# Causal grouped-query attention with linear bias, then a routed expert layer

A Trainium2 kernel in raw Bass, and a series of changes to it. Each change is traced through the code, then its result is given.

The kernel runs one transformer layer in five engine programs ordered by explicit semaphores. Queries and keys are projected, split into bf16 parts and reloaded by SP as rows of `Q6` and `K6`; for each of eight units TensorE computes row-maximum tiles, which VectorE reduces, and score tiles in three PSUM banks, which ScalarE exponentiates into `probs`. Each group of four score tiles is weighted with `Vs` by `weigh`, after GpSimd has zeroed the later keys of the group's diagonal tile, which every group but the last has; threshold rows in `Q6` and `K6` add a large penalty to later keys beyond each 32-row boundary. Initial credits on `s_exp`, `s_pv`, `s_yev` and `s_yst` let the pipelines start, and each later count frees a slot or bank. The second half normalises the rows, runs a shared expert, scatters rows by expert through `xs_d`, and adds and normalises the routed result.

## The inputs

The reference program's inputs, by name, type and shape:

~~~text
L0_attn_x: float32 [2, 1024, 256]
L0_attn_Wq: float32 [256, 256]
L0_attn_Wk: float32 [256, 64]
L0_attn_Wv: float32 [256, 64]
L0_attn_Wo: float32 [256, 256]
L0_ffn_router_w: float32 [8, 256]
L0_ffn_gate_up_proj: float32 [8, 256, 1024]
L0_ffn_down_proj: float32 [8, 512, 256]
L0_ffn_shared_gate_w: float32 [256, 512]
L0_ffn_shared_up_w: float32 [256, 512]
L0_ffn_shared_down_w: float32 [512, 256]
~~~

## The kernel

This version passes the check below. Parts that the changes do not touch are left out, as marked.

~~~python
import concourse.bass as bass
from concourse import mybir
from contextlib import ExitStack
F32 = mybir.dt.float32
BF16 = mybir.dt.bfloat16
I32 = mybir.dt.int32
ALU = mybir.AluOpType
ACT = mybir.ActivationFunctionType
AX = mybir.AxisListType
P = 128
B, T, C = 2, 1024, 256
NTOK = B * T
NH, NG, D = 16, 4, 16
HG = NH // NG
NU = B * NG
E, H, I = 8, 256, 512
KC = C // P
NT = NTOK // P
CH = 512
NCH = NTOK // CH
TPC = CH // P
FC = I // P
NQ = T // P
M_ROWS, AL_ROWS = 3, 4
ROW0 = M_ROWS + AL_ROWS
Q_PART = (0, 0, 0, 1, 1, 2)
K_PART = (0, 1, 2, 0, 1, 0)
K_RUNS = ((0, 3), (3, 2), (5, 1))
TH0 = ROW0 + D * len(Q_PART)
SUBS = 32
TH = NQ * (P // SUBS - 1)
KROWS = TH0 + TH
assert KROWS <= P
SCALE = float(D) ** -0.5
EPS = 1e-5
MT = NTOK // P + E - 1
NZ = 4
VW = D + 1
VP = 32
STEP = 3
LOOPS = (NU - 2) // STEP
assert LOOPS * STEP == NU - 2
CF_ID, CF_SEL, CF_IOTA, CF_LE, CF_THR = 0, 128, 256, 264, 328
CF_J = CF_THR + NT
CF_TOK = CF_J + MT
CF_N = CF_TOK + NT
CB_ID, CB_MQK, CB_TRI, CB_ONE = 0, 128, 256, 384
CB_N = 512
def row_max_tiles():
    tiles = []
    for qi in range(NQ):
        w = min(qi + 1, 4) * P
        heads = [[0, 1, 2, 3]] if qi == 0 else [[0, 1], [2], [3]] if qi == 1 else [[h] for h in range(HG)]
        tiles += [(qi, hs[0], len(hs), 0, w, False) for hs in heads]
        if qi >= 4:
            w = (qi - 3) * P
            per = max(1, 4 * P // w) if w != 3 * P else 1
            tiles += [(qi, h, per, 4 * P, w, True) for h in range(0, HG, per)]
    return tiles
def prob_group(s):
    tiles = []
    for j in range(4):
        if s <= j:
            tiles.append((j, 0, j, s, s == 0, s == j))
        else:
            qi, i, at = NQ - 1 - j, s - j - 1, NQ - 2 - 2 * j
            kb = i if i < at else qi if i == at else i - 1
            tiles.append((j, 1, qi, kb, i == 0, s == GROUPS - 1))
    return sorted(tiles, key=lambda tile: tile[2] != tile[3])
def first_tiles(n):
    lots, i = len(JOBS) - FIRST_A, n - FIRST_A
    return range(i * (NA - 1) // lots, (i + 1) * (NA - 1) // lots)
JOBS = [(c, k) for c in (0, 1) for k in (0, 2)] + [(0, 1), (1, 1)] + [(c, k) for c in (2, 3) for k in (0, 2)] + [
    (2, 1), (3, 1)]
NJ = len(JOBS)
UNIT0_JOBS = 4
FIRST_A = 8
A_TILES = row_max_tiles()
NA = len(A_TILES) + 1
GROUPS = 9
SB = 3
LEAD, AHEAD = 2, 14
LONG, SHORT = "SMSMSMWMSM", "SMSMSMWMS"
ORDER = (SHORT, LONG) * 4 + (SHORT,)
assert NA % 2 == 0 and GROUPS % STEP == 0 and sum(o.count("M") for o in ORDER) == NA
def max_index(u, t, last=False):
    if t == NA - 1:
        return u * NA + NA - 1 if last else (u + 1) * NA + LEAD - 1
    if isinstance(u, int) and u == 0:
        return t
    return u * NA + (t - 1 if t < LEAD else t)
def max_stream(u):
    own = [(u, t) for t in range(NA - 1)]
    if u == 0:
        return own
    return own[:LEAD] + [(u - 1, NA - 1)] + own[LEAD:] + ([(u, NA - 1)] if u == NU - 1 else [])
def layer(nc, x_d, xT_d, wq_d, wk_d, wv_d, wo_d, rt_d, gu_d, dn_d, sg_d, su_d, sd_d, cf_d, cb_d, al_d, one_d, zero_d, thq_d, thk_d,
          out_d):
    with ExitStack() as ctx:
        def sb(name, shape, dt=F32):
            return ctx.enter_context(nc.sbuf_tensor(name, shape, dt))
        def sem(name):
            return ctx.enter_context(nc.semaphore(name))
        qparts_d = nc.dram_tensor("qparts", [3, NU * HG * D, T], BF16, kind="Internal").ap()
        kparts_d = nc.dram_tensor("kparts", [3, NU * D, T], BF16, kind="Internal").ap()
        yT_d = nc.dram_tensor("yT", [2, 4, VP, B * NH, P], F32, kind="Internal").ap()
        rden_d = nc.dram_tensor("rden", [B, 2, 4, NH, P], F32, kind="Internal").ap()
        xs_d = nc.dram_tensor("xs", [MT * P, C + 1], F32, kind="Internal").ap()
        acc_d = nc.dram_tensor("acc", [NTOK + NZ, C], F32, kind="Internal").ap()
        ps = ctx.enter_context(nc.psum_tensor("ps", [P, 8, 512], F32))
        wgu = sb("wgu", [P, E * KC * 2 * I])
        qk_or_dn = sb("qk_or_dn", [P, E * FC * H])
        qk16 = qk_or_dn[:, :].bitcast(BF16)
        Q6 = [qk16[:, i * HG * T:(i + 1) * HG * T].rearrange("p (h t) -> p h t", h=HG) for i in range(STEP)]
        k_at = STEP * HG * T
        K6 = [qk16[:, k_at + i * T:k_at + (i + 1) * T] for i in range(STEP)]
        wdn = qk_or_dn
# ... lines 118 to 176 left out
        slot = sb("slot", [P, NT], I32)
        after = sb("after", [P, MT, E])
        etf = sb("etf", [P, MT])
        et = sb("et", [P, MT], I32)
        tok = sb("tok", [P, MT], I32)
        zst = [sb(f"zst{i}", [P, 6]) for i in range(NZ)]
        zmv = [sb(f"zmv{i}", [P, 2]) for i in range(NZ)]
        zrs = [sb(f"zrs{i}", [P, 1]) for i in range(NZ)]
        idf = cf[:, CF_ID:CF_ID + P]
        sel = cf[0:NH, CF_SEL:CF_SEL + P]
        def hidden_part(c, f):
            return hT0 if f == 0 and c % 2 else hT[:, f, :]
        id16 = cb[:, CB_ID:CB_ID + P]
        mask_qk = cb[:, CB_MQK:CB_MQK + P]
        tri = cb[:, CB_TRI:CB_TRI + P]
        ones = cb[:, CB_ONE:CB_ONE + P]
        s_wq, s_w0, s_x, s_wo, s_wsh, s_wgu, s_wdn = (
            sem(n) for n in ("s_wq", "s_w0", "s_x", "s_wo", "s_wsh", "s_wgu", "s_wdn"))
        s_xT = [sem(f"s_xT{i}") for i in range(NCH)]
        s_prj, s_ph, s_pr, s_pm, s_pl, s_vT, s_vps, s_vev = (
            sem(n) for n in ("s_prj", "s_ph", "s_pr", "s_pm", "s_pl", "s_vT", "s_vps", "s_vev"))
        s_pw = [sem(f"s_pw{i}") for i in range(3)]
        s_one, s_seen = sem("s_one"), sem("s_seen")
        s_qk = [sem(f"s_qk{i}") for i in range(STEP)]
        s_vinit, s_vs = sem("s_vinit"), sem("s_vs")
        s_aps, s_amax, s_split, s_mparts, s_mrow = (
            sem(n) for n in ("s_aps", "s_amax", "s_split", "s_mparts", "s_mrow"))
        s_st, s_exp, s_mask, s_pv, s_yev = (sem(n) for n in ("s_st", "s_exp", "s_mask", "s_pv", "s_yev"))
        s_yst = [sem(f"s_yst{i}") for i in range(2)]
        s_den, s_rd, s_rds = sem("s_den"), sem("s_rd"), sem("s_rds")
        s_ch = [sem(f"s_ch{i}") for i in range(NCH)]
        s_rb, s_yn, s_op, s_res, s_bn, s_rstd, s_x1, s_tp, s_x1T, s_lg = (
            sem(n) for n in ("s_rb", "s_yn", "s_op", "s_res", "s_bn", "s_rstd", "s_x1", "s_tp", "s_x1T", "s_lg"))
        s_half = sem("s_half")
        s_zero, s_zf = sem("s_zero"), sem("s_zf")
        s_rt, s_oh, s_rank, s_ez, s_score, s_slot, s_xsc = (
            sem(n) for n in ("s_rt", "s_oh", "s_rank", "s_ez", "s_score", "s_slot", "s_xsc"))
        s_sc = sem("s_sc")
        s_g, s_u, s_sg, s_h, s_dn, s_acc = (sem(n) for n in ("s_g", "s_u", "s_sg", "s_h", "s_dn", "s_acc"))
        s_xs = [sem(f"s_xs{i}") for i in range(2)]
        s_et, s_ete, s_eg, s_eu, s_es, s_eh, s_eht, s_ehe, s_ed = (
            sem(n) for n in ("s_et", "s_ete", "s_eg", "s_eu", "s_es", "s_eh", "s_eht", "s_ehe", "s_ed"))
        s_accd, s_tok = (sem(n) for n in ("s_accd", "s_tok"))
        s_zin = [sem(f"s_zin{i}") for i in range(NZ)]
        s_z, s_zst, s_zmv, s_zrs, s_fin = (sem(n) for n in ("s_z", "s_zst", "s_zmv", "s_zrs", "s_fin"))
        s_out = [sem(f"s_out{i}") for i in range(NZ)]
        S_QK = 16 * (2 + len(Q_PART) + len(K_RUNS))
        def a_bank(u, t):
            if u == 0 and t < NA - 1:
                return t % 3
            return (0, 1, 7)[max_index(u, t, u == NU - 1) % 3]
        block = ctx.enter_context(nc.Block())
        @block.sync
        def _(sp):
            def wait_for(sem, value):
                sp.wait_ge(sem, value)
                sp.sem_inc(s_seen, 1)
            def load_unit(u, i):
                load_unit_head(u, i)
                load_unit_q(u, i)
                load_unit_k(u, i)
            def load_unit_head(u, i):
                sp.dma_start(Q6[i][0:M_ROWS, :, :].rearrange("p h t -> p (h t)"), zero_d).then_inc(s_qk[i], 16)
                sp.dma_start(K6[i][M_ROWS:ROW0, :], al_d[bass.ds(u * AL_ROWS, AL_ROWS), :]).then_inc(s_qk[i], 16)
            def load_unit_q(u, i):
                for s, part in enumerate(Q_PART):
                    r = ROW0 + s * D
                    sp.dma_start(Q6[i][r:r + D, :, :], qparts_d[part, bass.ds(u * HG * D, HG * D), :]
                                 .rearrange("(h d) t -> d h t", h=HG)).then_inc(s_qk[i], 16)
            def load_unit_k(u, i):
                for s, n in K_RUNS:
                    r = ROW0 + s * D
                    sp.dma_start(K6[i][r:r + n * D, :], kparts_d[0:n, bass.ds(u * D, D), :]).then_inc(s_qk[i], 16)
            def store_y(u, bank):
                wait_for(s_yev, u * 2 + (bank + 1 + 2))
                sp.dma_start(yT_d[bank].rearrange("j d h t -> (j d) h t")[:, bass.ds(u * HG, HG), :],
                             yU[:, bank, :].rearrange("p (h t) -> p h t", h=HG)).then_inc(s_yst[bank], 16)
            def max_rows(u, i, last=False):
                sp.wait_ge(s_amax, max_index(u, NA - 1, last) + 1)
                n = HG * NQ
                for p in range(3):
                    sp.dma_start(Q6[i][p:p + 1, :, :].rearrange("o h t -> o (h t)")
                                 .rearrange("o (a b) -> o a b", a=n),
                                 mrow[p * n:(p + 1) * n, :]).then_inc(s_mrow, 16)
            def load_den(b):
                sp.dma_start(den[:, b * P:(b + 1) * P],
                             yT_d[:, :, D, b * NH:(b + 1) * NH, :].rearrange("a j h t -> (a j) h t")
                             ).then_inc(s_den, 16)
            def store_rden(b):
                sp.wait_ge(s_rd, b + 1)
                sp.dma_start(rden_d[b].rearrange("a j h t -> (a j h) t"),
                             den[:, b * P:(b + 1) * P]).then_inc(s_rds, 16)
                sp.wait_ge(s_rds, 16 * (b + 1))
            def load_yT(c):
                b, n = c // 2, D // KC
                for kc in range(KC):
                    for j in range(TPC):
                        sp.dma_start(yTc[c % 3][:, kc, j * P:(j + 1) * P],
                                     yT_d[c % 2, j, kc * n:(kc + 1) * n, b * NH:(b + 1) * NH, :]
                                     ).then_inc(s_ch[c], 16)
            def load_rden(c):
                sp.dma_start(rdc[c % 2].rearrange("h (j t) -> h j t", j=TPC),
                             rden_d[c // 2, c % 2].rearrange("j h t -> h j t")).then_inc(s_ch[c], 16)
            def step(u, k, last=False, more=True):
                if more:
                    sp.wait_ge(s_pv, u * GROUPS + 3)
                    load_unit(u + 2, (k + 2) % STEP)
                store_y(u, 0)
                if not last:
                    max_rows(u + 1, (k + 1) % STEP, isinstance(u, int) and u == NU - 2)
                store_y(u, 1)
            def load_x(c):
                sp.dma_start(xTc[:, c], xT_d[:, c * CH:(c + 1) * CH].rearrange("(k p) t -> p k t", p=P)
                             ).then_inc(s_xT[c], 16)
            load_x(0)
            sp.dma_start(wq, wq_d.rearrange("(k p) n -> p k n", p=P)).then_inc(s_wq, 16)
            sp.dma_start(wkv[:, :, 0:NG * D], wk_d.rearrange("(k p) n -> p k n", p=P)).then_inc(s_w0, 16)
            sp.dma_start(wkv[:, :, NG * D:P], wv_d.rearrange("(k p) n -> p k n", p=P)).then_inc(s_w0, 16)
            load_x(1)
            sp.dma_start(cf[:], cf_d).then_inc(s_w0, 16)
            sp.dma_start(cb[:], cb_d).then_inc(s_w0, 16)
            load_x(2)
            load_x(3)
            for i in range(STEP):
                sp.dma_start(Q6[i][M_ROWS:ROW0, :, :].rearrange("p h t -> p (h t)"), one_d).then_inc(s_one, 16)
                sp.dma_start(K6[i][0:M_ROWS, :], one_d[0:M_ROWS, 0:T]).then_inc(s_one, 16)
                sp.dma_start(Q6[i][TH0:KROWS, :, :].rearrange("p h t -> p (h t)"), thq_d).then_inc(s_one, 16)
                sp.dma_start(K6[i][TH0:KROWS, :], thk_d).then_inc(s_one, 16)
            for n in range(NJ):
                sp.wait_ge(s_pl, n + 1)
                c, k = JOBS[n]
                b, col = c // 2, (c % 2) * CH
                if k < 2:
                    r, m, dst = b * NH * D + k * P, P, qparts_d
                else:
                    r, m, dst = b * NG * D, NG * D, kparts_d
                sp.dma_start(dst[:, r:r + m, col:col + CH].rearrange("a r t -> r a t"),
# ... lines 314 to 340 left out
            for i in range(2):
                sp.wait_ge(s_yst[i], 16 * (NU + 1))
            load_den(1)
            load_yT(2)
# ... lines 345 to 351 left out
            for e in range(E):
                sp.dma_start(wdn[:, e * FC * H:(e + 1) * FC * H].rearrange("p (f n) -> p f n", f=FC),
                             dn_d[e].rearrange("(f p) n -> p f n", p=P)).then_inc(s_wdn, 16)
            def load_tile(j, k):
                sp.dma_start(xs[k], xs_d[bass.ds(j * P, P), :]).then_inc(s_xs[k], 16)
            acc_t = acc_d[0:NTOK, :].rearrange("(n p) c -> p n c", p=P)
            for c in range(NCH):
# ... lines 359 to 365 left out
            for j in range(MT - 2):
                sp.wait_ge(s_tok, j + 1)
                load_tile(j + 2, j % 2)
            sp.wait_ge(s_zf, 48)
            sp.wait_ge(s_accd, 16 * NCH)
            for i in range(NZ):
                sp.wait_ge(s_out[i], 16 * ((MT + NZ - 1 - i) // NZ))
        @block.tensor
        def _(pe):
            pe.wait_ge(s_wq, 16)
            def job(n):
# ... lines 377 to 385 left out
                mm.then_inc(s_prj, 1)
            def values(c):
                pe.wait_ge(s_vT, c + 1)
                if c >= 1:
                    pe.wait_ge(s_vev, c)
                for t in range(TPC):
                    mm = pe.transpose(ps[:, 3, t * NG * D:(t + 1) * NG * D], vT[:, t * P:(t + 1) * P],
                                      cf[NG * D:P, CF_ID + NG * D:CF_ID + P])
                mm.then_inc(s_vps, 1)
            def max_tile(u, k, t):
# ... lines 396 to 399 left out
                if t == NA - 1:
                    pe.wait_ge(s_mparts, u + 1)
                    pe.transpose(ps[0:3 * HG * NQ, bank, 0:P // 2].bitcast(BF16),
                                 mparts[:, :, :].rearrange("p a b -> p (a b)"), id16).then_inc(s_aps, 1)
                    return
                qi, h0, nh, k0, w, _ = A_TILES[t]
                diag = qi * P - k0
                for i in range(nh):
                    q = Q6[k][0:KROWS, h0 + i, qi * P:(qi + 1) * P]
                    o = ps[:, bank, i * w:(i + 1) * w]
                    masked = diag < w
                    mm = pe.matmul(o, q, K6[k][0:KROWS, k0:k0 + w], start=True, stop=not masked)
                    if masked:
                        mm = pe.matmul(o[:, diag:diag + P], id16, mask_qk, start=False, stop=True)
                mm.then_inc(s_aps, 1)
            def score(u, s, p):
                k, i = u % STEP, u * (4 * GROUPS) + 4 * s + p
                _, _, qi, kb, _, _ = prob_group(s)[p]
                if s == 0 and p == 0:
                    pe.wait_ge(s_mrow, u * 48 + 48)
                    pe.wait_ge(s_vs, u + 1)
                pe.wait_ge(s_exp, i + 1)
                o = ps[:, 4 + i % SB, :]
                pe.matmul(o, K6[k][0:KROWS, kb * P:(kb + 1) * P], Q6[k][0:KROWS, :, qi * P:(qi + 1) * P],
                          start=True, stop=True).then_inc(s_st, 1)
            def weigh(u, s):
                pe.wait_ge(s_exp, u * (4 * GROUPS) + 4 * s + 4 + SB)
                if s <= 1:
                    pe.wait_ge(s_yev, u * 2 + s + 1)
                if s < GROUPS - 1:
                    pe.wait_ge(s_mask, u * (GROUPS - 1) + s + 1)
                for p, (j, bank, _, kb, begins, ends) in enumerate(prob_group(s)):
                    mm = pe.matmul(ps[32 * j:32 * j + VP, 2 + bank, :], Vs[:, u % STEP, kb, :],
                                   probs[:, 4 * (s % 3) + p, :], start=begins, stop=ends, skip_group_check=True)
                mm.then_inc(s_pv, 1)
            def some(todo, n):
                for v, t in todo[:n]:
                    if t == 0:
                        pe.wait_ge(s_qk[v % STEP], S_QK * (v // STEP + 1))
                    max_tile(v, v % STEP, t)
                del todo[:n]
            def step(u):
                todo = max_stream(u + 1)[AHEAD:] if u + 1 < NU else []
                if u + 2 < NU:
                    todo += max_stream(u + 2)[:AHEAD]
                for s in range(1, GROUPS + 1):
                    at = 0
                    for c in ORDER[s - 1]:
                        if c == "M":
                            some(todo, 1)
                        elif c == "W":
                            weigh(u, s - 1)
                        elif s < GROUPS or u + 1 < NU:
                            score(u + s // GROUPS, s % GROUPS, at)
                            at += 1
                assert not todo
            for n in range(NJ):
                if n == 1:
                    pe.wait_ge(s_w0, 16 * 4)
                job(n)
                if n and JOBS[n - 1][1] == 2:
                    values(JOBS[n - 1][0])
                if n == FIRST_A + 1:
                    pe.wait_ge(s_one, 64 * STEP)
                    pe.wait_ge(s_qk[0], S_QK)
                if n > FIRST_A:
                    for t in first_tiles(n - 1):
                        max_tile(0, 0, t)
            for t in first_tiles(NJ - 1):
                max_tile(0, 0, t)
            some(max_stream(1)[:AHEAD], AHEAD)
            for p in range(4):
                score(0, 0, p)
            for u in range(NU):
                step(u)
            def spread(c):
                pe.wait_ge(s_ch[c], 16 * (KC * TPC + 1))
                if c >= 2:
                    pe.wait_ge(s_yn, c - 1)
                pe.matmul(ps[:, c % 2, :], sel, rdc[c % 2], start=True, stop=True).then_inc(s_rb, 1)
            def project(c):
                pe.wait_ge(s_yn, c + 1)
# ... lines 482 to 506 left out
            def gate_up(n):
                c, f = n // FC, n % FC
                if n >= 2:
                    pe.wait_ge(s_h, n - 1)
                for w, bank, done in ((wsg, 0, s_g), (wsu, 1, s_u)):
                    for kc in range(KC):
                        mm = pe.matmul(ps[:, bank + 2 * (n % 2), :], w[:, kc, f * P:(f + 1) * P],
                                       x1T[:, kc, c * CH:(c + 1) * CH], start=kc == 0, stop=kc == KC - 1)
                    mm.then_inc(done, 1)
            def down(c):
                pe.wait_ge(s_h, FC * (c + 1))
                for t in range(TPC):
                    n = c * TPC + t
                    if n >= 2:
                        pe.wait_ge(s_acc, n - 1)
                    for f in range(FC):
                        mm = pe.matmul(ps[:, 4 + n % 2, 0:H], hidden_part(c, f)[:, t * P:(t + 1) * P], wsd[:, f, :],
                                       start=f == 0, stop=f == FC - 1)
                    mm.then_inc(s_dn, 1)
            def rows_T(j):
                k = j % 2
                pe.wait_ge(s_xs[k], (j // 2 + 1) * 16)
                if j >= 1:
                    pe.wait_ge(s_ete, j)
                for kc in range(KC):
                    mm = pe.transpose(ps[:, 6, kc * P:(kc + 1) * P], xs[k][:, kc * P:(kc + 1) * P], idf)
                mm.then_inc(s_et, 1)
            pe.wait_ge(s_wo, 32)
            pe.wait_ge(s_yev, 2 * NU + 2)
            spread(0)
            for c in range(NCH):
# ... lines 538 to 586 left out
            def hidden_T(j):
                k = j % 2
                pe.wait_ge(s_eh, j + 1)
                if j >= 2:
                    pe.wait_ge(s_ehe, j - 1)
                for f in range(FC):
                    mm = pe.transpose(ps[:, 4 + k, f * P:(f + 1) * P], eh[k][:, f * P:(f + 1) * P], idf)
                mm.then_inc(s_eht, 1)
            def expert_down(j):
                pe.wait_ge(s_ehe, j + 1)
                if j >= 1:
                    pe.wait_ge(s_z, j)
                for f in range(FC):
                    mm = pe.matmul(ps[:, 7, 0:H], ehT[j % 2][:, f, :],
                                   wdn[:, bass.ds(experts[j] * (FC * H) + f * H, H)],
                                   start=f == 0, stop=f == FC - 1)
                mm.then_inc(s_ed, 1)
            pe.wait_ge(s_wgu, 16 * E)
            pe.wait_ge(s_wdn, 16 * E)
            expert_up(0)
# ... lines 607 to 615 left out
        def _(act):
            def put_values(c):
                act.wait_ge(s_vps, c + 1)
                b = c // 2
                for t in range(TPC):
                    kb = (c % 2) * TPC + t
                    ins = act.activation(V_all[:, b * NG:(b + 1) * NG, kb, 0:D],
                                         ps[:, 3, t * NG * D:(t + 1) * NG * D].rearrange("p (g d) -> p g d", g=NG),
                                         ACT.Copy)
                ins.then_inc(s_vev, 1)
            later_loads = [(x_all[:], x_d, s_x), (wo[:], wo_d, s_wo), (rt[:], rt_d, s_wo), (wsg[:], sg_d, s_wsh),
                           (wsu[:], su_d, s_wsh), (wsd[:], sd_d, s_wsh)]
            for n in range(NJ):
                c, k = JOBS[n]
# ... lines 630 to 634 left out
                i = 2 * (n - FIRST_A - 1)
                for dst, src, done in later_loads[i:i + 2] if i >= 0 else []:
                    act.dma_start(dst, src.rearrange("(k p) n -> p k n", p=P)).then_inc(done, 16)
                if k == 2:
                    if c >= 1:
                        act.wait_ge(s_vps, c)
                    act.activation(vT, ps[NG * D:P, 4 + n % 4, :], ACT.Copy).then_inc(s_vT, 1)
                if n and JOBS[n - 1][1] == 2:
                    put_values(JOBS[n - 1][0])
            def weights(u, s):
                for p in range(4):
                    act.wait_ge(s_st, u * (4 * GROUPS) + 4 * s + p + 1)
                    if p == 0:
                        act.wait_ge(s_pv, u * GROUPS + s + 1)
                    act.activation(probs[:, 4 * (s % 3) + p, :], ps[:, 4 + (4 * s + p) % SB, :], ACT.Exp, scale=SCALE
                                   ).then_inc(s_exp, 1)
            def step(u, last=False):
                for s in range(1, GROUPS):
                    weights(u, s)
                    if s == 4:
                        act.wait_ge(s_pv, u * GROUPS + 4 + 3)
                        act.wait_ge(s_yst[0], u * 16 + 16)
                        act.activation(yU[:, 0, :], ps[:, 2, :], ACT.Copy).then_inc(s_yev, 1)
                if not last:
                    weights(u + 1, 0)
                act.wait_ge(s_pv, u * GROUPS + GROUPS + 3)
                act.wait_ge(s_yst[1], u * 16 + 16)
                act.activation(yU[:, 1, :], ps[:, 3, :], ACT.Copy).then_inc(s_yev, 1)
            weights(0, 0)
            with act.Fori(0, LOOPS, 1) as it:
                for k in range(STEP):
                    step(it * STEP + k)
            for u in range(LOOPS * STEP, NU):
                step(u, last=u == NU - 1)
            for c in range(NCH):
                for kc in range(KC):
# ... lines 671 to 679 left out
            def rows_T(j):
                k = j % 2
                act.wait_ge(s_et, j + 1)
                if j >= 2:
                    act.wait_ge(s_eu, j - 1)
                act.activation(xsT[k].rearrange("p k t -> p (k t)"), ps[:, 6, 0:C], ACT.Copy).then_inc(s_ete, 1)
                act.activation(tok[:, j:j + 1], xs[k][:, C:C + 1], ACT.Copy).then_inc(s_tok, 1)
            def silu(j):
                k = j % 2
                act.wait_ge(s_eg, j + 1)
                if j >= 2:
                    act.wait_ge(s_eh, j - 1)
                act.activation(esG[k], ps[:, 2 * k, :], ACT.Silu).then_inc(s_es, 1)
            def hidden_T(j):
                k = j % 2
                act.wait_ge(s_eht, j + 1)
                if j >= 2:
                    act.wait_ge(s_ed, j - 1)
                act.activation(ehT[k].rearrange("p f t -> p (f t)"), ps[:, 4 + k, :], ACT.Copy).then_inc(s_ehe, 1)
# ... lines 699 to 708 left out
        def _(dve):
            def reduce_tile(u, t):
                qi, h0, nh, k0, w, second = A_TILES[t]
                dve.wait_ge(s_aps, max_index(u, t) + 1)
                o = mx1[:, h0:h0 + nh, qi - 4] if second else mx0[:, h0:h0 + nh, qi]
                dve.tensor_reduce(o, ps[:, a_bank(u, t), 0:nh * w].rearrange("p (h w) -> p h w", h=nh), AX.X,
                                  ALU.max).then_inc(s_amax, 1)
# ... lines 716 to 727 left out
            dve.wait_ge(s_vev, NCH)
            dve.memset(credit[:, 0:1], 0.0).then_inc(s_exp, SB)
            dve.memset(credit[:, 1:2], 0.0).then_inc(s_pv, 3)
            dve.memset(credit[:, 2:3], 0.0).then_inc(s_yev, 2)
            dve.memset(credit[:, 3:4], 0.0).then_inc(s_yst[0], 16)
            dve.memset(credit[:, 4:5], 0.0).then_inc(s_yst[1], 16)
            def split_max(u):
                dve.wait_ge(s_amax, max_index(u, NA - 2) + 1)
                dve.tensor_tensor(mx0[:, :, 4:NQ], mx0[:, :, 4:NQ], mx1[:], ALU.max).then_inc(s_split, 1)
                dve.wait_ge(s_split, u * 4 + 1)
                m = mx0[:, :, :].rearrange("p h q -> p (h q)")
                dve.tensor_scalar(mparts[:, 0, :], m, -1.0, None, ALU.mult).then_inc(s_split, 1)
                dve.wait_ge(s_split, u * 4 + 2)
                dve.scalar_tensor_tensor(mrest[:], m, -1.0, mparts[:, 0, :], ALU.mult, ALU.subtract
# ... lines 742 to 746 left out
            def turned_max(u):
                dve.wait_ge(s_aps, max_index(u, NA - 1, u == NU - 1) + 1)
                if u > 0:
                    dve.wait_ge(s_mrow, u * 48)
                dve.tensor_copy(mrow[:], ps[0:3 * HG * NQ, a_bank(u, NA - 1), 0:P // 2].bitcast(BF16)
                                ).then_inc(s_amax, 1)
# ... lines 753 to 761 left out
            def invert(b):
                dve.wait_ge(s_den, 16 * (b + 1))
                dve.reciprocal(den[:, b * P:(b + 1) * P], den[:, b * P:(b + 1) * P]).then_inc(s_rd, 1)
            invert(0)
            def normalise(c):
                dve.wait_ge(s_rb, c + 1)
                dve.tensor_tensor(yTc[c % 3], yTc[c % 3], ps[:, c % 2:c % 2 + 1, :].broadcast_to([P, KC, CH]), ALU.mult
                                  ).then_inc(s_yn, 1)
            def residual(c):
                for n in range(c * TPC, (c + 1) * TPC):
                    dve.wait_ge(s_op, n + 1)
                    dve.tensor_tensor(x_all[:, n, :], ps[:, 2 + n % 2, 0:C], x_all[:, n, :], ALU.add).then_inc(s_res, 1)
                    dve.wait_ge(s_res, n + 1)
                    dve.bn_stats(bst[:, n, :], x_all[:, n, :]).then_inc(s_bn, 1)
                for i, n in enumerate(range(c * TPC, (c + 1) * TPC)):
                    dve.wait_ge(s_bn, 2 * TPC * c + i + 1)
                    dve.bn_aggr(mv[:, n, :], bst[:, n, :]).then_inc(s_bn, 1)
            def scale_rows(c):
                for n in range(c * TPC, (c + 1) * TPC):
                    ins = dve.tensor_scalar(x_all[:, n, :], x_all[:, n, :], mv[:, n, 0:1], rstd[:, n:n + 1],
                                            ALU.subtract, ALU.mult)
                return ins
# ... lines 784 to 796 left out
            def chain(ins):
                count[0] += 1
                ins.then_inc(s_rt, 1)
                dve.wait_ge(s_rt, count[0])
            def over_e(ap):
                return ap.rearrange("p (n o) -> p n o", o=1).broadcast_to([P, NT, E])
# ... lines 803 to 814 left out
            def hidden(n):
                c, f = n // FC, n % FC
                dve.wait_ge(s_sg, n + 1)
                dve.wait_ge(s_u, n + 1)
                if f == 0 and c >= 2:
                    dve.wait_ge(s_dn, TPC * (c - 1))
                elif f >= 1 and c >= 1:
                    dve.wait_ge(s_dn, TPC * c)
                dve.tensor_tensor(hidden_part(c, f), sG[n % 2], ps[:, 2 * (n % 2) + 1, :], ALU.mult).then_inc(s_h, 1)
# ... lines 824 to 859 left out
            def hidden_rows(j):
                k = j % 2
                dve.wait_ge(s_es, j + 1)
                dve.wait_ge(s_eu, j + 1)
                if j >= 2:
                    dve.wait_ge(s_eht, j - 1)
                dve.tensor_tensor(eh[k], esG[k], ps[:, 2 * k + 1, :], ALU.mult).then_inc(s_eh, 1)
            def add_rows(j):
                k = j % NZ
                dve.wait_ge(s_ed, j + 1)
                dve.wait_ge(s_zin[k], (j // NZ + 1) * 16)
                dve.tensor_tensor(z[k], ps[:, 7, 0:H], z[k], ALU.add).then_inc(s_z, 1)
                dve.wait_ge(s_z, j + 1)
                dve.bn_stats(zst[k][:], z[k]).then_inc(s_zst, 1)
                dve.wait_ge(s_zst, j + 1)
                dve.bn_aggr(zmv[k][:], zst[k][:]).then_inc(s_zmv, 1)
            def finish(j):
                k = j % NZ
                dve.wait_ge(s_zmv, j + 1)
                dve.wait_ge(s_zrs, 2 * j + 2)
                dve.tensor_scalar(z[k], z[k], zmv[k][:, 0:1], zrs[k][:], ALU.subtract, ALU.mult).then_inc(s_fin, 1)
# ... lines 881 to 889 left out
        def _(pool):
            pool.memset(V_all[:, :, :, D:VW], 1.0).then_inc(s_vinit, 1)
            pool.memset(Vs[:], 0.0).then_inc(s_vinit, 1)
            pool.memset(rows[:, :, 0:C], 0.0).then_inc(s_zero, 1)
            for i in range(NZ):
                pool.memset(rows[:, i::NZ, C:C + 1], float(NTOK + i)).then_inc(s_zero, 1)
            pool.memset(half[:], -0.5).then_inc(s_half, 1)
            for n in range(NJ):
                m = P if JOBS[n][1] < 2 else NG * D
                pool.wait_ge(s_pm, n + 1)
                pool.tensor_tensor(parts0[n % 3][0:m, 2, :], rest0[n % 3][0:m, :], parts0[n % 3][0:m, 1, :],
                                   ALU.subtract).then_inc(s_pl, 1)
            pool.wait_ge(s_vinit, 2)
            pool.wait_ge(s_vev, NCH)
            def values(u, k):
                pool.tensor_copy(Vs[:, k, :, 0:VW], V_all[:, bass.ds(u, 1), :, :].rearrange("p o n d -> p (o n) d")
                                 ).then_inc(s_vs, 1)
            for u in range(2):
                values(u, u)
            def load_gate_up(e):
                pool.dma_start(wgu[:, e * KC * 2 * I:(e + 1) * KC * 2 * I].rearrange("p (k n) -> p k n", k=KC),
                               gu_d[e].rearrange("(k p) n -> p k n", p=P)).then_inc(s_wgu, 16)
            def zero_slots():
                pool.wait_ge(s_zero, 1 + NZ)
                xs_t = xs_d.rearrange("(n p) c -> p n c", p=P)
                pool.dma_start(xs_t[:, 0:NT, :], rows[:]).then_inc(s_zf, 16)
                pool.dma_start(xs_t[:, NT:MT, :], rows[:, 0:MT - NT, :]).then_inc(s_zf, 16)
                pool.dma_start(acc_d[NTOK:NTOK + NZ, :], rows[0:NZ, 0, 0:C]).then_inc(s_zf, 16)
            zero = pool.to_reg(0.0)
            def mask_probs(u, s):
                pool.wait_ge(s_exp, u * (4 * GROUPS) + 4 * s + 1 + SB)
                tile = probs[:, 4 * (s % 3), :].rearrange("p (h t) -> p h t", h=HG)
                pool.affine_select(tile, tile, [[0, HG], [1, P]], ALU.is_ge, zero, base=0, channel_multiplier=-1
                                   ).then_inc(s_mask, 1)
            for u in range(NU):
                for s in range(GROUPS - 1):
                    mask_probs(u, s)
                    if s == 1 and u + 2 < NU:
                        pool.wait_ge(s_pv, u * GROUPS + 3)
                        values(u + 2, (u + 2) % STEP)
                    if s == 3 and u == 1:
                        zero_slots()
                    if s in (3, 5) and 2 <= u < NU - 2:
                        load_gate_up(2 * u - 4 + s // 5)
            def inverse_root(c, done, value, out_sem, n_out):
                v = slice(c * TPC, (c + 1) * TPC)
                pool.wait_ge(done, value)
                pool.tensor_scalar(rstd[:, v], mv[:, v, 1], EPS, None, ALU.add).then_inc(s_half, 1)
                pool.wait_ge(s_half, n_out)
                pool.tensor_tensor(rstd[:, v], rstd[:, v], half[:, v], ALU.pow).then_inc(out_sem, 1)
            for c in range(NCH):
                inverse_root(c, s_bn, 2 * TPC * (c + 1), s_rstd, c + 2)
            pool.wait_ge(s_slot, 1)
            pool.wait_ge(s_score, 1)
            pool.wait_ge(s_zf, 48)
            pool.tensor_copy(rows[:, :, C], cf[:, CF_TOK:CF_TOK + NT]).then_inc(s_xsc, 1)
            for n in range(NT):
                pool.tensor_scalar(rows[:, n, 0:C], x_all[:, n, :], score[:, n:n + 1], None, ALU.mult
                                   ).then_inc(s_xsc, 1)
            for n in range(NT):
                pool.wait_ge(s_xsc, n + 2)
                pool.indirect_dma_start(xs_d, bass.IndirectOffsetOnAxis(ap=slot[:, n:n + 1], axis=0), rows[:, n, :],
                                        None).then_inc(s_sc, 16)
            pool.wait_ge(s_sc, 16 * NT)
            pool.wait_ge(s_accd, 16 * NCH)
            def fetch(j):
                pool.wait_ge(s_tok, j + 1)
                if j >= NZ:
                    pool.wait_ge(s_out[j % NZ], (j // NZ) * 16)
                pool.indirect_dma_start(z[j % NZ], None, acc_d, bass.IndirectOffsetOnAxis(ap=tok[:, j:j + 1], axis=0)
                                        ).then_inc(s_zin[j % NZ], 16)
            def spread_of(j):
                k = j % NZ
                pool.wait_ge(s_zmv, j + 1)
                pool.tensor_scalar(zrs[k][:], zmv[k][:, 1:2], EPS, None, ALU.add).then_inc(s_zrs, 1)
                pool.wait_ge(s_zrs, 2 * j + 1)
                pool.tensor_tensor(zrs[k][:], zrs[k][:], half[:, 0:1], ALU.pow).then_inc(s_zrs, 1)
            def store(j):
                pool.wait_ge(s_fin, j + 1)
                pool.indirect_dma_start(out_d, bass.IndirectOffsetOnAxis(ap=tok[:, j:j + 1], axis=0), z[j % NZ], None
                                        ).then_inc(s_out[j % NZ], 16)
            for j in range(2):
                fetch(j)
            for j in range(MT):
# ... lines 974 to 976 left out
                if j >= 1:
                    store(j - 1)
            store(MT - 1)
def constants():
    bf16 = mybir.dt.np(BF16)
    import numpy as np
    cf = np.zeros((P, CF_N), np.float32)
    cf[:, CF_ID:CF_ID + P] = np.eye(P)
    cf[0:NH, CF_SEL:CF_SEL + P] = np.arange(P)[None, :] % NH == np.arange(NH)[:, None]
    cf[:, CF_IOTA:CF_IOTA + E] = np.arange(E) - E
    cf[:, CF_THR:CF_THR + NT] = np.arange(NT) * P
    cf[:, CF_LE:CF_LE + E * E] = (np.arange(E)[None, :] <= np.arange(E)[:, None]).ravel()
    cf[:, CF_J:CF_J + MT] = np.arange(MT)
    cf[:, CF_TOK:CF_TOK + NT] = np.arange(NT)[None, :] * P + np.arange(P)[:, None]
    big = -3e38
    a = np.arange(P)
    cb = np.zeros((P, CB_N), np.float32)
    cb[:, CB_ID:CB_ID + P] = np.eye(P)
    cb[:, CB_MQK:CB_MQK + P] = np.where(a[None, :] > a[:, None], big, 0)
    cb[:, CB_TRI:CB_TRI + P] = a[:, None] < a[None, :]
    cb[:, CB_ONE:CB_ONE + P] = 1
    cb = cb.astype(bf16)
    base = 2.0 ** (-2.0 ** -1)
    slopes = np.array([base * base ** i for i in range(NG)], np.float32).astype(np.float64)
    rest = np.arange(T)[None, :] * slopes[:, None] / SCALE
    al = np.zeros((NG, AL_ROWS, T), bf16)
    for p in range(AL_ROWS):
        al[:, p] = rest.astype(bf16)
        rest = rest - al[:, p].astype(np.float64)
    al = np.concatenate([al.reshape(NG * AL_ROWS, T)] * B)
    one = np.ones((AL_ROWS, HG * T), bf16)
    zero = np.zeros((M_ROWS, HG * T), bf16)
    at = np.array([t for t in range(T) if t % P and t % SUBS == 0])
    thk = (np.arange(T)[None, :] >= at[:, None]).astype(bf16)
    thq = np.tile(np.where(np.arange(T)[None, :] < at[:, None], -1e37, 0), (1, HG)).astype(bf16)
    return {"cf": cf, "cb": cb, "al": al, "one": one, "zero": zero, "thq": thq, "thk": thk}
def kernel(L0_attn_x, L0_attn_Wq, L0_attn_Wk, L0_attn_Wv, L0_attn_Wo, L0_ffn_router_w, L0_ffn_gate_up_proj,
           L0_ffn_down_proj, L0_ffn_shared_gate_w, L0_ffn_shared_up_w, L0_ffn_shared_down_w):
    import numpy as np
    import concourse.bacc as bacc
    from concourse.bass_utils import run_bass_kernel_spmd
    x = np.ascontiguousarray(L0_attn_x).reshape(NTOK, C)
    arrays = {
        "x": x, "xT": np.ascontiguousarray(x.T), "wq": L0_attn_Wq, "wk": L0_attn_Wk, "wv": L0_attn_Wv,
        "wo": np.asarray(L0_attn_Wo).reshape(NH, D, C).transpose(1, 0, 2).reshape(NH * D, C),
        "rt": np.ascontiguousarray(np.asarray(L0_ffn_router_w).T),
        "gu": L0_ffn_gate_up_proj,
        "dn": L0_ffn_down_proj, "sg": L0_ffn_shared_gate_w, "su": L0_ffn_shared_up_w, "sd": L0_ffn_shared_down_w,
    }
    arrays = {n: np.ascontiguousarray(a) for n, a in arrays.items()} | constants()
    nc = bacc.Bacc("TRN2", target_bir_lowering=False, num_devices=1)
    aps = [nc.dram_tensor(f"in_{n}", a.shape, mybir.dt.from_np(a.dtype), kind="ExternalInput").ap()
           for n, a in arrays.items()]
    out = nc.dram_tensor("out", (NTOK + NZ, C), F32, kind="ExternalOutput").ap()
    layer(nc, *aps, out)
    r = run_bass_kernel_spmd(nc, [{f"in_{n}": a for n, a in arrays.items()}], core_ids=[0])
    return r.results[0]["out"][:NTOK].reshape(B, T, C)
~~~

## The check

Each version is built for the chip and then run in the instruction-level simulator with its race detector on. The run must end, and the outputs must be finite and agree with the reference within bounds. A version can fail by a data race (a PSUM bank conflict among them), a semaphore race, a deadlock, NaN or inf, wrong values, a read of memory that it has not written, or a refusal by the build. The simulator fills memory that was never written with NaN and refuses most reads of bytes that still belong to an earlier tile.

## Change 1, to the kernel above

This one passes the check and is taken as given; a later change starts from it.

~~~diff
--- before.py
+++ after.py
@@ -641,6 +641,15 @@
                     act.activation(vT, ps[NG * D:P, 4 + n % 4, :], ACT.Copy).then_inc(s_vT, 1)
                 if n and JOBS[n - 1][1] == 2:
                     put_values(JOBS[n - 1][0])
+            def load_gate_up(e):
+                act.dma_start(wgu[:, e * KC * 2 * I:(e + 1) * KC * 2 * I].rearrange("p (k n) -> p k n", k=KC),
+                              gu_d[e].rearrange("(k p) n -> p k n", p=P)).then_inc(s_wgu, 16)
+            def zero_slots():
+                act.wait_ge(s_zero, 1 + NZ)
+                xs_t = xs_d.rearrange("(n p) c -> p n c", p=P)
+                act.dma_start(xs_t[:, 0:NT, :], rows[:]).then_inc(s_zf, 16)
+                act.dma_start(xs_t[:, NT:MT, :], rows[:, 0:MT - NT, :]).then_inc(s_zf, 16)
+                act.dma_start(acc_d[NTOK:NTOK + NZ, :], rows[0:NZ, 0, 0:C]).then_inc(s_zf, 16)
             def weights(u, s):
                 for p in range(4):
                     act.wait_ge(s_st, u * (4 * GROUPS) + 4 * s + p + 1)
~~~

## Change 2, to the kernel above

~~~diff
--- before.py
+++ after.py
@@ -44,8 +44,8 @@
 CF_J = CF_THR + NT
 CF_TOK = CF_J + MT
 CF_N = CF_TOK + NT
-CB_ID, CB_MQK, CB_TRI, CB_ONE = 0, 128, 256, 384
-CB_N = 512
+CB_ID, CB_MQK, CB_MKQ, CB_TRI, CB_ONE = 0, 128, 256, 768, 896
+CB_N = 1024
 def row_max_tiles():
     tiles = []
     for qi in range(NQ):
@@ -66,7 +66,7 @@
             qi, i, at = NQ - 1 - j, s - j - 1, NQ - 2 - 2 * j
             kb = i if i < at else qi if i == at else i - 1
             tiles.append((j, 1, qi, kb, i == 0, s == GROUPS - 1))
-    return sorted(tiles, key=lambda tile: tile[2] != tile[3])
+    return tiles
 def first_tiles(n):
     lots, i = len(JOBS) - FIRST_A, n - FIRST_A
     return range(i * (NA - 1) // lots, (i + 1) * (NA - 1) // lots)
~~~

The change returns the tiles of `prob_group` in the order of `j` instead of sorted with diagonal tiles first, and widens `cb` with an unused `CB_MKQ` range. Two things are to be checked: whether `probs[:, 4 * (s % 3), :]`, which `mask_probs` masks, holds the diagonal tile of every masked group, and whether `tri` and `ones` match the columns that `constants` fills.

For `s` from 0 to 7 `prob_group(s)` holds one tile with `qi == kb`: at `j = s` up to 3, at `j = 7 - s` above. `score` and `weigh` walk the same list, and ScalarE fills the slot `4 * (s % 3) + p` that `weigh` reads, so probabilities and values still pair. `mask_probs` always edits slot `4 * (s % 3)`, entry 0, which is now `j = 0`. That entry is diagonal only at `s` 0 and 7.

In groups 1 to 6 `affine_select` therefore zeroes valid keys of query tile 7 against key tiles 0 to 5, and the diagonal tiles of query tiles 1 to 6 go unmasked. The threshold rows cancel only keys in a later 32-row block, so keys after the query within its own block keep positive weight when `weigh` sums them.

`tri` and `ones` slice `cb` at 768 and 896, and `constants` fills those columns through the same names in an array of `CB_N` 1024. That place holds. The `s_mask` counts are unchanged, so the run ends, with attention rows built from the wrong keys.

Verdict: it gives wrong values.

Result: the version gave wrong values.

~~~text
output 0 (2, 1024, 256): relative error 7.727e-01 (under 2e-2 is asked for); farthest at (1, 325, 230): 1.5096718072891235 for -3.4980735778808594
~~~

## Change 3, on top of change 1

~~~diff
--- before.py
+++ after.py
@@ -659,6 +659,12 @@
                                    ).then_inc(s_exp, 1)
             def step(u, last=False):
                 for s in range(1, GROUPS):
+                    if isinstance(u, int) and u == NU - 2 and s <= 5:
+                        load_gate_up(s - 1)
+                    if last and s <= E - 5:
+                        load_gate_up(4 + s)
+                    if last and s == E - 4:
+                        zero_slots()
                     weights(u, s)
                     if s == 4:
                         act.wait_ge(s_pv, u * GROUPS + 4 + 3)
@@ -915,15 +921,6 @@
                                  ).then_inc(s_vs, 1)
             for u in range(2):
                 values(u, u)
-            def load_gate_up(e):
-                pool.dma_start(wgu[:, e * KC * 2 * I:(e + 1) * KC * 2 * I].rearrange("p (k n) -> p k n", k=KC),
-                               gu_d[e].rearrange("(k p) n -> p k n", p=P)).then_inc(s_wgu, 16)
-            def zero_slots():
-                pool.wait_ge(s_zero, 1 + NZ)
-                xs_t = xs_d.rearrange("(n p) c -> p n c", p=P)
-                pool.dma_start(xs_t[:, 0:NT, :], rows[:]).then_inc(s_zf, 16)
-                pool.dma_start(xs_t[:, NT:MT, :], rows[:, 0:MT - NT, :]).then_inc(s_zf, 16)
-                pool.dma_start(acc_d[NTOK:NTOK + NZ, :], rows[0:NZ, 0, 0:C]).then_inc(s_zf, 16)
             zero = pool.to_reg(0.0)
             def mask_probs(u, s):
                 pool.wait_ge(s_exp, u * (4 * GROUPS) + 4 * s + 1 + SB)
@@ -936,10 +933,6 @@
                     if s == 1 and u + 2 < NU:
                         pool.wait_ge(s_pv, u * GROUPS + 3)
                         values(u + 2, (u + 2) % STEP)
-                    if s == 3 and u == 1:
-                        zero_slots()
-                    if s in (3, 5) and 2 <= u < NU - 2:
-                        load_gate_up(2 * u - 4 + s // 5)
             def inverse_root(c, done, value, out_sem, n_out):
                 v = slice(c * TPC, (c + 1) * TPC)
                 pool.wait_ge(done, value)
~~~

The change issues the `wgu` loads and the `zero_slots` stores from ScalarE during the last two units, and removes them from GpSimd. Two things are to be checked: whether the conditions in `step` run all `E` loads and `zero_slots` exactly once, so that `s_wgu` and `s_zf` reach their awaited counts, and whether ScalarE's waits order those DMAs after every earlier access of the same bytes.

The `Fori` covers `u` 0 to 5 with an index that is no Python int, so only `step(6)` and `step(7)` meet the conditions. At `u` 6, `s` 1 to 5 issues loads 0 to 4; at `u` 7, `s` 1 to 3 issues loads 5 to 7 and `s` 4 issues `zero_slots`. Eight loads bring `s_wgu` to 128 and three stores bring `s_zf` to 48, as awaited. `act.wait_ge(s_zero, 1 + NZ)` asks for 5, which GpSimd's memsets of `rows` deliver before its unit loop.

In the version it starts from, GpSimd's last load, at `u` 5 and `s` 5, stood behind `s_exp` 204, `s_pv` 48 and the masks up to that group. ScalarE ends `step(5)` behind `s_pv` 57, so `weigh(5, 8)` is complete; TensorE waited there for `s_exp` 219, and in `weigh(5, 7)` for `s_mask` 48. Everything ordered before the old loads is ordered before the new ones, and by then `wgu` already owned those bytes. GpSimd rewrites `rows` only behind `pool.wait_ge(s_zf, 48)`.

Verdict: it passes the check.

Result: the version passed the check.

## Change 4, on top of change 3

~~~diff
--- before.py
+++ after.py
@@ -26,11 +26,7 @@
 Q_PART = (0, 0, 0, 1, 1, 2)
 K_PART = (0, 1, 2, 0, 1, 0)
 K_RUNS = ((0, 3), (3, 2), (5, 1))
-TH0 = ROW0 + D * len(Q_PART)
-SUBS = 32
-TH = NQ * (P // SUBS - 1)
-KROWS = TH0 + TH
-assert KROWS <= P
+KROWS = ROW0 + D * len(Q_PART)
 SCALE = float(D) ** -0.5
 EPS = 1e-5
 MT = NTOK // P + E - 1
@@ -44,8 +40,8 @@
 CF_J = CF_THR + NT
 CF_TOK = CF_J + MT
 CF_N = CF_TOK + NT
-CB_ID, CB_MQK, CB_TRI, CB_ONE = 0, 128, 256, 384
-CB_N = 512
+CB_ID, CB_MQK, CB_MKQ, CB_TRI, CB_ONE = 0, 128, 256, 768, 896
+CB_N = 1024
 def row_max_tiles():
     tiles = []
     for qi in range(NQ):
@@ -66,7 +62,7 @@
             qi, i, at = NQ - 1 - j, s - j - 1, NQ - 2 - 2 * j
             kb = i if i < at else qi if i == at else i - 1
             tiles.append((j, 1, qi, kb, i == 0, s == GROUPS - 1))
-    return sorted(tiles, key=lambda tile: tile[2] != tile[3])
+    return tiles
 def first_tiles(n):
     lots, i = len(JOBS) - FIRST_A, n - FIRST_A
     return range(i * (NA - 1) // lots, (i + 1) * (NA - 1) // lots)
@@ -94,7 +90,7 @@
     if u == 0:
         return own
     return own[:LEAD] + [(u - 1, NA - 1)] + own[LEAD:] + ([(u, NA - 1)] if u == NU - 1 else [])
-def layer(nc, x_d, xT_d, wq_d, wk_d, wv_d, wo_d, rt_d, gu_d, dn_d, sg_d, su_d, sd_d, cf_d, cb_d, al_d, one_d, zero_d, thq_d, thk_d,
+def layer(nc, x_d, xT_d, wq_d, wk_d, wv_d, wo_d, rt_d, gu_d, dn_d, sg_d, su_d, sd_d, cf_d, cb_d, al_d, one_d, zero_d,
           out_d):
     with ExitStack() as ctx:
         def sb(name, shape, dt=F32):
@@ -188,6 +184,7 @@
             return hT0 if f == 0 and c % 2 else hT[:, f, :]
         id16 = cb[:, CB_ID:CB_ID + P]
         mask_qk = cb[:, CB_MQK:CB_MQK + P]
+        mask_kq = cb[:, CB_MKQ:CB_MKQ + HG * P]
         tri = cb[:, CB_TRI:CB_TRI + P]
         ones = cb[:, CB_ONE:CB_ONE + P]
         s_wq, s_w0, s_x, s_wo, s_wsh, s_wgu, s_wdn = (
@@ -300,8 +297,6 @@
             for i in range(STEP):
                 sp.dma_start(Q6[i][M_ROWS:ROW0, :, :].rearrange("p h t -> p (h t)"), one_d).then_inc(s_one, 16)
                 sp.dma_start(K6[i][0:M_ROWS, :], one_d[0:M_ROWS, 0:T]).then_inc(s_one, 16)
-                sp.dma_start(Q6[i][TH0:KROWS, :, :].rearrange("p h t -> p (h t)"), thq_d).then_inc(s_one, 16)
-                sp.dma_start(K6[i][TH0:KROWS, :], thk_d).then_inc(s_one, 16)
             for n in range(NJ):
                 sp.wait_ge(s_pl, n + 1)
                 c, k = JOBS[n]
@@ -420,17 +415,17 @@
                     pe.wait_ge(s_vs, u + 1)
                 pe.wait_ge(s_exp, i + 1)
                 o = ps[:, 4 + i % SB, :]
+                if kb == qi:
+                    pe.matmul(o, id16, mask_kq, start=True, stop=False)
                 pe.matmul(o, K6[k][0:KROWS, kb * P:(kb + 1) * P], Q6[k][0:KROWS, :, qi * P:(qi + 1) * P],
-                          start=True, stop=True).then_inc(s_st, 1)
+                          start=kb != qi, stop=True).then_inc(s_st, 1)
             def weigh(u, s):
                 pe.wait_ge(s_exp, u * (4 * GROUPS) + 4 * s + 4 + SB)
                 if s <= 1:
                     pe.wait_ge(s_yev, u * 2 + s + 1)
-                if s < GROUPS - 1:
-                    pe.wait_ge(s_mask, u * (GROUPS - 1) + s + 1)
-                for p, (j, bank, _, kb, begins, ends) in enumerate(prob_group(s)):
+                for j, bank, _, kb, begins, ends in prob_group(s):
                     mm = pe.matmul(ps[32 * j:32 * j + VP, 2 + bank, :], Vs[:, u % STEP, kb, :],
-                                   probs[:, 4 * (s % 3) + p, :], start=begins, stop=ends, skip_group_check=True)
+                                   probs[:, 4 * (s % 3) + j, :], start=begins, stop=ends, skip_group_check=True)
                 mm.then_inc(s_pv, 1)
             def some(todo, n):
                 for v, t in todo[:n]:
@@ -460,7 +455,7 @@
                 if n and JOBS[n - 1][1] == 2:
                     values(JOBS[n - 1][0])
                 if n == FIRST_A + 1:
-                    pe.wait_ge(s_one, 64 * STEP)
+                    pe.wait_ge(s_one, 32 * STEP)
                     pe.wait_ge(s_qk[0], S_QK)
                 if n > FIRST_A:
                     for t in first_tiles(n - 1):
@@ -921,18 +916,10 @@
                                  ).then_inc(s_vs, 1)
             for u in range(2):
                 values(u, u)
-            zero = pool.to_reg(0.0)
-            def mask_probs(u, s):
-                pool.wait_ge(s_exp, u * (4 * GROUPS) + 4 * s + 1 + SB)
-                tile = probs[:, 4 * (s % 3), :].rearrange("p (h t) -> p h t", h=HG)
-                pool.affine_select(tile, tile, [[0, HG], [1, P]], ALU.is_ge, zero, base=0, channel_multiplier=-1
-                                   ).then_inc(s_mask, 1)
-            for u in range(NU):
-                for s in range(GROUPS - 1):
-                    mask_probs(u, s)
-                    if s == 1 and u + 2 < NU:
-                        pool.wait_ge(s_pv, u * GROUPS + 3)
-                        values(u + 2, (u + 2) % STEP)
+            with pool.Fori(0, LOOPS, 1) as it:
+                for k in range(STEP):
+                    pool.wait_ge(s_pv, it * (STEP * GROUPS) + (k * GROUPS + 3))
+                    values(it * STEP + (k + 2), (k + 2) % STEP)
             def inverse_root(c, done, value, out_sem, n_out):
                 v = slice(c * TPC, (c + 1) * TPC)
                 pool.wait_ge(done, value)
@@ -995,6 +982,7 @@
     cb = np.zeros((P, CB_N), np.float32)
     cb[:, CB_ID:CB_ID + P] = np.eye(P)
     cb[:, CB_MQK:CB_MQK + P] = np.where(a[None, :] > a[:, None], big, 0)
+    cb[:, CB_MKQ:CB_MKQ + HG * P] = np.tile(np.where(a[:, None] > a[None, :], big, 0), (1, HG))
     cb[:, CB_TRI:CB_TRI + P] = a[:, None] < a[None, :]
     cb[:, CB_ONE:CB_ONE + P] = 1
     cb = cb.astype(bf16)
@@ -1008,10 +996,7 @@
     al = np.concatenate([al.reshape(NG * AL_ROWS, T)] * B)
     one = np.ones((AL_ROWS, HG * T), bf16)
     zero = np.zeros((M_ROWS, HG * T), bf16)
-    at = np.array([t for t in range(T) if t % P and t % SUBS == 0])
-    thk = (np.arange(T)[None, :] >= at[:, None]).astype(bf16)
-    thq = np.tile(np.where(np.arange(T)[None, :] < at[:, None], -1e37, 0), (1, HG)).astype(bf16)
-    return {"cf": cf, "cb": cb, "al": al, "one": one, "zero": zero, "thq": thq, "thk": thk}
+    return {"cf": cf, "cb": cb, "al": al, "one": one, "zero": zero}
 def kernel(L0_attn_x, L0_attn_Wq, L0_attn_Wk, L0_attn_Wv, L0_attn_Wo, L0_ffn_router_w, L0_ffn_gate_up_proj,
            L0_ffn_down_proj, L0_ffn_shared_gate_w, L0_ffn_shared_up_w, L0_ffn_shared_down_w):
     import numpy as np
~~~

The change replaces the threshold rows and `mask_probs` with a `mask_kq` matmul in `score`, cuts `KROWS`, indexes `probs` by `j`, and puts GpSimd's `values` copies in a `Fori`. Two things are to be checked: whether the `mask_kq` and score matmuls accumulate so that masked entries become zero after `ACT.Exp`, and whether each `s_pv` wait in the `Fori` frees the `Vs` slot being rewritten.

On a diagonal tile `score` multiplies `id16` by `mask_kq` with `start=True`, writing -3e38 into `o` where the key row exceeds the query column and zero elsewhere, for all four heads. The second matmul has `start=False` on the same 512 columns; the Trainium skill's page "PSUM — Partial Sum Buffer" states that such a matmul adds where the bit is set. Both follow `pe.wait_ge(s_exp, i + 1)`, by which tile `i - 3` of that bank has been read, and only the second raises `s_st`. Sums near -3e38 are finite, and `ACT.Exp` at 0.25 gives zero. In the unsorted list `p` equals `j`, so `weigh` reads the slots ScalarE wrote. `KROWS` is 103, the rows still loaded, and `s_one` reaches 96.

With `u = it * STEP + k`, the `Fori` waits for `s_pv` at `9 * u + 3`. Less 3 credits, every `weigh` of units before `u` is complete. Slot `(k + 2) % STEP` was last read by unit `u - 1`, so it is free; at `u` 0 it is unused. Six copies serve units 2 to 7.

Verdict: it passes the check.

Result: the version passed the check.

## Change 5, on top of change 3

~~~diff
--- before.py
+++ after.py
@@ -44,8 +44,8 @@
 CF_J = CF_THR + NT
 CF_TOK = CF_J + MT
 CF_N = CF_TOK + NT
-CB_ID, CB_MQK, CB_TRI, CB_ONE = 0, 128, 256, 384
-CB_N = 512
+CB_ID, CB_MQK, CB_MKQ, CB_TRI, CB_ONE = 0, 128, 256, 768, 896
+CB_N = 1024
 def row_max_tiles():
     tiles = []
     for qi in range(NQ):
@@ -66,7 +66,7 @@
             qi, i, at = NQ - 1 - j, s - j - 1, NQ - 2 - 2 * j
             kb = i if i < at else qi if i == at else i - 1
             tiles.append((j, 1, qi, kb, i == 0, s == GROUPS - 1))
-    return sorted(tiles, key=lambda tile: tile[2] != tile[3])
+    return tiles
 def first_tiles(n):
     lots, i = len(JOBS) - FIRST_A, n - FIRST_A
     return range(i * (NA - 1) // lots, (i + 1) * (NA - 1) // lots)
@@ -94,7 +94,7 @@
     if u == 0:
         return own
     return own[:LEAD] + [(u - 1, NA - 1)] + own[LEAD:] + ([(u, NA - 1)] if u == NU - 1 else [])
-def layer(nc, x_d, xT_d, wq_d, wk_d, wv_d, wo_d, rt_d, gu_d, dn_d, sg_d, su_d, sd_d, cf_d, cb_d, al_d, one_d, zero_d, thq_d, thk_d,
+def layer(nc, x_d, xT_d, wq_d, wk_d, wv_d, wo_d, rt_d, gu_d, dn_d, sg_d, su_d, sd_d, cf_d, cb_d, al_d, one_d, zero_d,
           out_d):
     with ExitStack() as ctx:
         def sb(name, shape, dt=F32):
@@ -188,6 +188,7 @@
             return hT0 if f == 0 and c % 2 else hT[:, f, :]
         id16 = cb[:, CB_ID:CB_ID + P]
         mask_qk = cb[:, CB_MQK:CB_MQK + P]
+        mask_kq = cb[:, CB_MKQ:CB_MKQ + HG * P]
         tri = cb[:, CB_TRI:CB_TRI + P]
         ones = cb[:, CB_ONE:CB_ONE + P]
         s_wq, s_w0, s_x, s_wo, s_wsh, s_wgu, s_wdn = (
@@ -201,7 +202,7 @@
         s_vinit, s_vs = sem("s_vinit"), sem("s_vs")
         s_aps, s_amax, s_split, s_mparts, s_mrow = (
             sem(n) for n in ("s_aps", "s_amax", "s_split", "s_mparts", "s_mrow"))
-        s_st, s_exp, s_mask, s_pv, s_yev = (sem(n) for n in ("s_st", "s_exp", "s_mask", "s_pv", "s_yev"))
+        s_st, s_exp, s_pv, s_yev = (sem(n) for n in ("s_st", "s_exp", "s_pv", "s_yev"))
         s_yst = [sem(f"s_yst{i}") for i in range(2)]
         s_den, s_rd, s_rds = sem("s_den"), sem("s_rd"), sem("s_rds")
         s_ch = [sem(f"s_ch{i}") for i in range(NCH)]
@@ -300,8 +301,6 @@
             for i in range(STEP):
                 sp.dma_start(Q6[i][M_ROWS:ROW0, :, :].rearrange("p h t -> p (h t)"), one_d).then_inc(s_one, 16)
                 sp.dma_start(K6[i][0:M_ROWS, :], one_d[0:M_ROWS, 0:T]).then_inc(s_one, 16)
-                sp.dma_start(Q6[i][TH0:KROWS, :, :].rearrange("p h t -> p (h t)"), thq_d).then_inc(s_one, 16)
-                sp.dma_start(K6[i][TH0:KROWS, :], thk_d).then_inc(s_one, 16)
             for n in range(NJ):
                 sp.wait_ge(s_pl, n + 1)
                 c, k = JOBS[n]
@@ -420,17 +419,17 @@
                     pe.wait_ge(s_vs, u + 1)
                 pe.wait_ge(s_exp, i + 1)
                 o = ps[:, 4 + i % SB, :]
+                if kb == qi:
+                    pe.matmul(o, id16, mask_kq, start=True, stop=False)
                 pe.matmul(o, K6[k][0:KROWS, kb * P:(kb + 1) * P], Q6[k][0:KROWS, :, qi * P:(qi + 1) * P],
-                          start=True, stop=True).then_inc(s_st, 1)
+                          start=kb != qi, stop=True).then_inc(s_st, 1)
             def weigh(u, s):
                 pe.wait_ge(s_exp, u * (4 * GROUPS) + 4 * s + 4 + SB)
                 if s <= 1:
                     pe.wait_ge(s_yev, u * 2 + s + 1)
-                if s < GROUPS - 1:
-                    pe.wait_ge(s_mask, u * (GROUPS - 1) + s + 1)
-                for p, (j, bank, _, kb, begins, ends) in enumerate(prob_group(s)):
+                for j, bank, _, kb, begins, ends in prob_group(s):
                     mm = pe.matmul(ps[32 * j:32 * j + VP, 2 + bank, :], Vs[:, u % STEP, kb, :],
-                                   probs[:, 4 * (s % 3) + p, :], start=begins, stop=ends, skip_group_check=True)
+                                   probs[:, 4 * (s % 3) + j, :], start=begins, stop=ends, skip_group_check=True)
                 mm.then_inc(s_pv, 1)
             def some(todo, n):
                 for v, t in todo[:n]:
@@ -460,7 +459,7 @@
                 if n and JOBS[n - 1][1] == 2:
                     values(JOBS[n - 1][0])
                 if n == FIRST_A + 1:
-                    pe.wait_ge(s_one, 64 * STEP)
+                    pe.wait_ge(s_one, 32 * STEP)
                     pe.wait_ge(s_qk[0], S_QK)
                 if n > FIRST_A:
                     for t in first_tiles(n - 1):
@@ -921,18 +920,10 @@
                                  ).then_inc(s_vs, 1)
             for u in range(2):
                 values(u, u)
-            zero = pool.to_reg(0.0)
-            def mask_probs(u, s):
-                pool.wait_ge(s_exp, u * (4 * GROUPS) + 4 * s + 1 + SB)
-                tile = probs[:, 4 * (s % 3), :].rearrange("p (h t) -> p h t", h=HG)
-                pool.affine_select(tile, tile, [[0, HG], [1, P]], ALU.is_ge, zero, base=0, channel_multiplier=-1
-                                   ).then_inc(s_mask, 1)
-            for u in range(NU):
-                for s in range(GROUPS - 1):
-                    mask_probs(u, s)
-                    if s == 1 and u + 2 < NU:
-                        pool.wait_ge(s_pv, u * GROUPS + 3)
-                        values(u + 2, (u + 2) % STEP)
+            with pool.Fori(0, LOOPS, 1) as it:
+                for k in range(STEP):
+                    pool.wait_ge(s_pv, it * (STEP * GROUPS) + (k * GROUPS + 3))
+                    values(it * STEP + (k + 2), (k + 2) % STEP)
             def inverse_root(c, done, value, out_sem, n_out):
                 v = slice(c * TPC, (c + 1) * TPC)
                 pool.wait_ge(done, value)
@@ -995,6 +986,7 @@
     cb = np.zeros((P, CB_N), np.float32)
     cb[:, CB_ID:CB_ID + P] = np.eye(P)
     cb[:, CB_MQK:CB_MQK + P] = np.where(a[None, :] > a[:, None], big, 0)
+    cb[:, CB_MKQ:CB_MKQ + HG * P] = np.tile(np.where(a[:, None] > a[None, :], big, 0), (1, HG))
     cb[:, CB_TRI:CB_TRI + P] = a[:, None] < a[None, :]
     cb[:, CB_ONE:CB_ONE + P] = 1
     cb = cb.astype(bf16)
@@ -1008,10 +1000,7 @@
     al = np.concatenate([al.reshape(NG * AL_ROWS, T)] * B)
     one = np.ones((AL_ROWS, HG * T), bf16)
     zero = np.zeros((M_ROWS, HG * T), bf16)
-    at = np.array([t for t in range(T) if t % P and t % SUBS == 0])
-    thk = (np.arange(T)[None, :] >= at[:, None]).astype(bf16)
-    thq = np.tile(np.where(np.arange(T)[None, :] < at[:, None], -1e37, 0), (1, HG)).astype(bf16)
-    return {"cf": cf, "cb": cb, "al": al, "one": one, "zero": zero, "thq": thq, "thk": thk}
+    return {"cf": cf, "cb": cb, "al": al, "one": one, "zero": zero}
 def kernel(L0_attn_x, L0_attn_Wq, L0_attn_Wk, L0_attn_Wv, L0_attn_Wo, L0_ffn_router_w, L0_ffn_gate_up_proj,
            L0_ffn_down_proj, L0_ffn_shared_gate_w, L0_ffn_shared_up_w, L0_ffn_shared_down_w):
     import numpy as np
~~~

The change replaces `mask_probs` with a `mask_kq` matmul in `score`, drops the `thq` and `thk` inputs and loads, removes `s_mask`, and puts GpSimd's `values` copies in a `Fori`. Two things are to be checked: whether every row in `0:KROWS` of `Q6` and `K6` is written before `max_tile` and `score` read it, and whether `probs` is filled and read at the same `j`.

`KROWS` is still `TH0 + TH`, 103 + 24 = 127, and `max_tile` contracts `Q6[k][0:KROWS, ...]` with `K6[k][0:KROWS, ...]`. In `Q6`, `zero_d` fills rows 0 to 2, `one_d` rows 3 to 6, and six parts of 16 rows fill 7 to 102. In `K6`, `one_d` fills 0 to 2, `al_d` 3 to 6, and `K_RUNS` 7 to 102. Rows 103 to 126 came from `thq_d` and `thk_d`, whose loads the diff deletes.

The waits let this through: `s_one` gets 2 × 16 × 3 = 96, exactly `32 * STEP`, and `s_qk[0]` gets 11 × 16 = 176, exactly `S_QK`. At `n` 9 TensorE goes on to `max_tile(0, 0, 0)`, whose matmul reads 24 unset rows of `qk_or_dn` in each operand. Their products would enter every score sum, so the fault is one of values as well as of the simulator's rule.

ScalarE fills `probs` at `4 * (s % 3) + p`, and the unsorted list makes `p` equal `j`, which `weigh` reads. That place holds, but the first `max_tile` comes earlier.

Verdict: it reads memory that it has not written, or goes out of bounds.

Result: the version read memory that it had not written, or went out of bounds.

~~~text
RuntimeError: Attempt to read data for sbuf tensor qk_or_dn (id: 7) accessed memory that's partially uninitialized
~~~
